# A change to a kernel

A Trainium2 kernel in Tile for eight cores. Each change is traced through the code before it is run; then its result is given, and at the end why.

## The inputs

From the reference program:

~~~python
kernel_name = 'mk_decoder_postln_d1_seqx_r8_98181a'
~~~

The reference program's inputs, by name, type and shape, before any split over the cores:

~~~text
x: bfloat16 [16, 128, 128]
ctx_1024: bfloat16 [16, 128, 128]
L0_attn_Wq: bfloat16 [128, 128]
L0_attn_bq: bfloat16 [128]
L0_attn_Wk: bfloat16 [128, 128]
L0_attn_bk: bfloat16 [128]
L0_attn_Wv: bfloat16 [128, 128]
L0_attn_bv: bfloat16 [128]
L0_attn_Wo: bfloat16 [128, 128]
L0_attn_bo: bfloat16 [128]
L0_attn_rel_k: bfloat16 [41, 8]
L0_attn_rel_v: bfloat16 [41, 8]
L0_xattn_Wq: bfloat16 [128, 128]
L0_xattn_bq: bfloat16 [128]
L0_xattn_Wk: bfloat16 [128, 128]
L0_xattn_bk: bfloat16 [128]
L0_xattn_Wv: bfloat16 [128, 128]
L0_xattn_bv: bfloat16 [128]
L0_xattn_Wo: bfloat16 [128, 128]
L0_xattn_bo: bfloat16 [128]
L0_ffn_router_w: bfloat16 [128, 8]
L0_ffn_router_b: bfloat16 [8]
L0_ffn_sw1: bfloat16 [128, 256]
L0_ffn_sb1: bfloat16 [256]
L0_ffn_sw2: bfloat16 [256, 128]
L0_ffn_sb2: bfloat16 [128]
L0_ffn_rw1: bfloat16 [8, 128, 256]
L0_ffn_rb1: bfloat16 [8, 256]
L0_ffn_rw2: bfloat16 [8, 256, 128]
L0_ffn_rb2: bfloat16 [8, 128]
~~~

## The kernel

This version passes the check below.

~~~python
import concourse.bass as bass
from concourse import mybir
BF = mybir.dt.bfloat16
F32 = mybir.dt.float32
I32 = mybir.dt.int32
ACTF = mybir.ActivationFunctionType
ALU = mybir.AluOpType
EN = mybir.EngineType
WARM = {'xT_p': 5, 'S1_0': 1, 'x1T_p_1': 1, 'XO_0': 1, 'OT_pb_1': 3}
KVX_BANK, WR_BANK = 1, 0
EPS = 1e-5
ORDER = """
WTv WTvc a.S1 WoR qB0c qB2c v a.E1 a.S2 vSa qB1c c.S3 a.E2 c.S0 c.E3 Wo2 c.E0 c.S1 Wo2c0 WTx c.E1 Wo2c1 a.S0
ctxc a.S3 WTxc a.E0 c.S2 a.E3 c.R0 a.R0 c.E2 c.rn0 a.R1 a.rn0 a.V a.rn1 a.rn2 a.rn3 c.V a.nA0 a.rn4 a.nA1 c.R1
a.p1 c.nA0 c.rn1 a.tA c.nA1 a.r1 a.oA:A c.rn2 c.rn3 WR c.rn4 a.ro1 kvx srw WRh a.l1_0 WRl a.l1_1 a.M0 a.l1_2
kXc a.l1_3 c.tA a.l1_4 vxc c.p1 a.l1_5 c.oA:V c.r1 a.l1_6 a.l1_7 c.ro1 a.T1 c.M0 a.t1 a.M1 c.l1_0 a.M3 a.xq
c.l1_1 c.M1 c.l1_2 a.qx c.l1_3 a.X013 c.l1_4 a.M2 c.l1_5 a.e1 c.l1_6 a.X2 c.l1_7 a.e3 c.T1 c.M3 c.t1 a.e0
a.lg1 c.xq a.e2 c.qx a.O0 a.O1 a.O3 a.p2 a.O2 c.X013 a.nB0 c.M2 a.nB1 c.e0 c.X2 a.tB c.e3 a.hb0 a.oB:V c.O0
c.e2 c.lg1 a.ro2 a.hb1 c.e1 a.l2_0 a.lg2 c.p2 a.l2_1 a.l2_2 tbl a.g0 c.O1 a.l2_3 c.O3 c.O2 a.l2_4 c.nB0 a.l2_5
c.nB1 chk1 a.l2_6 c.tB a.l2_7 c.hb0 c.oB:A a.g1 a.T2 a.g2 c.ro2 c.lg2 a.t2 c.hb1 a.th c.l2_0 a.h0 a.g3 c.l2_1
a.h1 a.w0 c.g0 a.G0 c.l2_2 a.w1 chk2 c.l2_3 a.w2 c.l2_4 a.G1 chk3 a.hb2 c.l2_5 a.h2 a.w3 c.l2_6 a.w4 a.hb3
c.l2_7 a.G2 a.wb c.g1 c.g2 a.wT c.T2 c.g3 c.th a.hb4 a.gs0 a.h4 a.wTc:A a.h3 c.t2 a.gs1 a.G4 a.yp c.h0 a.G3
c.w0 a.gs2 a.d0 c.w1 a.d1 c.G0 a.gs4 a.d2 c.w2 a.gs3 c.h1 c.w3 c.hb2 c.w4 c.G1 c.h2 c.wb c.G2 c.wT c.hb3 c.gs1
c.wTc:A c.hb4 c.h3 c.gs2 c.yp c.h4 c.gs0 c.G3 a.d3 a.d4 c.d0 c.G4 c.gs3 c.d1 c.d2 c.gs4 a.l3_0 c.d3 c.d4
a.l3_1 a.l3_2 a.l3_3 a.l3_4 a.l3_5 a.l3_6 a.l3_7
"""
SAFE = """
S0 E0 S1 E1 S2 E2 S3 E3 R0 R1 V rn0 rn1 rn2 rn3 rn4 nA0 nA1 p1 r1 tA oA ro1 l1_0 l1_1 l1_2 l1_3 l1_4 l1_5 l1_6
l1_7 T1 t1 xq qx M0 M1 M3 M2 X013 X2 e0 e1 e3 e2 O0 O1 O3 O2 nB0 nB1 p2 tB oB ro2 lg1 lg2 l2_0 l2_1 l2_2 l2_3
l2_4 l2_5 l2_6 l2_7 T2 t2 g0 g1 g2 g3 th w0 w1 w2 w3 w4 wb wT wTc hb0 h0 G0 gs0 hb1 h1 G1 gs1 hb2 h2 G2 gs2
hb3 h3 G3 gs3 hb4 h4 G4 gs4 yp d0 d1 d2 d3 d4 l3_0 l3_1 l3_2 l3_3 l3_4 l3_5 l3_6 l3_7
"""
LO, HI = 1e-25, 1e25
SCALE = 8.0 ** -0.5
ALL = [list(range(8))]
def input_shard_spec():
    s = (("core_a", "core_b", "hbm"), None, None)
    return {"x": s, "ctx_1024": s}
def V(t, p0, np_, off, dims):
    pst = t.ap[0][0]
    return bass.AP(t.tensor, t.offset + p0 * pst + off, [[pst, np_]] + [list(d) for d in dims])
def kernel(tc, ins, outs):
    nc = tc.nc
    out = outs[0][:, :, :]
    g_ = lambda k: ins[k][tuple(slice(None) for _ in ins[k].shape)]
    A = "L0_attn_"
    X = "L0_xattn_"
    FF = "L0_ffn_"
    sb = tc.alloc_tile_pool(name="sb", bufs=1)
    dr = tc.alloc_tile_pool(name="dr", bufs=1, space=bass.MemoryType.DRAM)
    psp = tc.alloc_tile_pool(name="ps", bufs=1, space=bass.MemoryType.PSUM)
    def st(shape, dt, name):
        return sb.tile(shape, dt, name=name)
    def mm(o, lhsT, rhs, start, stop):
        nc.tensor.matmul(o, lhsT=lhsT, rhs=rhs, start=start, stop=stop, skip_group_check=True)
    ones = st([128, 512], BF, "ones")
    def ps(shape, dt, bank, name):
        t = psp.tile([128, 512], F32, offset=bank * 2048, name=name)
        for _ in range(WARM.get(name, 0)):
            mm(t[:], ones[:, 0:128], ones[:], True, True)
        v = t[:] if dt == F32 else t[:].bitcast(dt)
        n = 1
        for k in shape[1:]:
            n *= k
        v = v[0:shape[0], 0:n]
        if len(shape) > 2:
            names = "abcd"[:len(shape) - 1]
            v = v.rearrange(f"p ({' '.join(names)}) -> p {' '.join(names)}", **dict(zip(names, shape[1:])))
        return v
    sy, gp, ve, sc = nc.sync, nc.gpsimd, nc.vector, nc.scalar
    AX = mybir.AxisListType.X
    col = lambda k: g_(k).rearrange("(n o) -> n o", o=1)
    bc = lambda k: g_(k).rearrange("(o n) -> o n", o=1).to_broadcast([128, g_(k).shape[0]])
    xt = st([128, 2, 128], BF, "xt")
    ctxt = st([128, 2, 128], BF, "ctxt")
    W = st([128, 8, 128], BF, "W")
    bcol = st([128, 5], BF, "bcol")
    bbc = st([128, 4, 128], BF, "bbc")
    relk_in = st([41, 8], BF, "relk_in")
    V2 = st([128, 128, 9], BF, "V2")
    rw_in = st([128, 8], BF, "rw_in")
    rbb_in = st([128, 8], BF, "rbb_in")
    rw = st([128, 8], BF, "rw")
    rbb = st([128, 8], BF, "rbb")
    WR = st([128, 2, 8], BF, "WR")
    srw = st([128, 8], F32, "srw")
    b1p = st([128, 128], BF, "b1p")
    rb2p = st([128, 128], BF, "rb2p")
    w1 = st([128, 9, 256], BF, "w1")
    w2 = st([128, 9, 2, 128], BF, "w2")
    relv = dr.tile([255, 9], BF, name="relv")
    rv = g_(A + "rel_v")
    ident = st([128, 128], BF, "ident")
    m16 = st([128, 16], F32, "m16")
    M16 = st([128, 16, 64], BF, "M16")
    m4 = st([128, 4], F32, "m4")
    mj = st([128, 4], F32, "mj")
    mb = st([128, 2], F32, "mb")
    mneg = st([128, 128], BF, "mneg")
    vx = st([128, 2, 16, 9], BF, "vx")
    vS = st([128, 2, 16, 9], BF, "vS")
    wgtP = [st([128, 128], BF, f"wgtP{u}") for u in range(2)]
    def prologue_loads():
        ve.memset(ones[:], 1.0)
        gp.memset(ident[:], 1.0)
        gp.affine_select(out=ident[:], in_=ident[:], pattern=[[-1, 128]], compare_op=ALU.is_equal,
                         fill=0.0, base=0, channel_multiplier=1)
        gp.memset(m16[:], 1.0)
        gp.affine_select(out=m16[:], in_=m16[:], pattern=[[-8, 16]], compare_op=ALU.is_ge,
                         fill=0.0, base=0, channel_multiplier=1)
        gp.affine_select(out=m16[:], in_=m16[:], pattern=[[8, 16]], compare_op=ALU.is_ge,
                         fill=0.0, base=7, channel_multiplier=-1)
        sy.dma_start(out=xt[:], in_=g_("x").rearrange("b q e -> q b e"))
        sc.dma_start(out=W[:, 0, :], in_=g_(A + "Wq"))
        sy.dma_start(out=W[:, 1, :], in_=g_(A + "Wk"))
        sc.dma_start(out=relk_in[:], in_=g_(A + "rel_k"))
        sy.dma_start(out=bcol[:, 0:1], in_=col(A + "bq"))
        sy.dma_start(out=bcol[:, 1:2], in_=col(A + "bk"))
        sy.dma_start(out=W[:, 2, :], in_=g_(A + "Wv"))
        sy.dma_start(out=W[:, 3, :], in_=g_(A + "Wo"))
        gp.dma_start(out=relv[107:148, 0:8], in_=rv)
        gp.dma_start(out=relv[0:107, 0:8], in_=rv[0:1, :].to_broadcast([107, 8]))
        gp.dma_start(out=relv[148:255, 0:8], in_=rv[40:41, :].to_broadcast([107, 8]))
        gp.dma_start(out=relv[:, 8:9].rearrange("r o -> o r"), in_=ones[0:1, 0:255])
        sy.dma_start(out=bbc[:, 0, :], in_=bc(A + "bv"))
        sy.dma_start(out=ctxt[:], in_=g_("ctx_1024").rearrange("b q e -> q b e"))
        sy.dma_start(out=W[:, 5, :], in_=g_(X + "Wk"))
        sy.dma_start(out=W[:, 6, :], in_=g_(X + "Wv"))
        sy.dma_start(out=W[:, 4, :], in_=g_(X + "Wq"))
        sy.dma_start(out=W[:, 7, :], in_=g_(X + "Wo"))
        ve.tensor_copy(out=M16[:], in_=V(m16, 0, 128, 0, [[1, 16], [0, 64]]))
        ve.tensor_reduce(out=m4[:], in_=m16[:].rearrange("p (a i) -> p i a", i=4), axis=AX, op=ALU.add)
        for s in range(4):
            ve.tensor_reduce(out=mj[:, s:s + 1], in_=m16[:, 4 * (3 - s):4 * (3 - s) + 4], axis=AX, op=ALU.add)
        ve.tensor_reduce(out=mb[:], in_=m16[:].rearrange("p (a b c) -> p b a c", b=2, c=2),
                         axis=mybir.AxisListType.XY, op=ALU.add)
    def late_loads():
        gp.memset(b1p[:], 0.0)
        gp.memset(rb2p[:], 0.0)
        gp.memset(mneg[:], 0.0)
        gp.affine_select(out=mneg[:], in_=mneg[:], pattern=[[1, 128]], compare_op=ALU.is_ge,
                         fill=-1e30, base=0, channel_multiplier=-1)
        gp.memset(vS[:], 1.0)
        gp.dma_start(out=bbc[:, 1, :], in_=bc(A + "bo"))
        gp.dma_start(out=bcol[:, 2:3], in_=col(X + "bq"))
        gp.dma_start(out=bcol[:, 3:4], in_=col(X + "bk"))
        gp.dma_start(out=bbc[:, 2, :], in_=bc(X + "bv"))
        gp.dma_start(out=bcol[:, 4:5], in_=col(X + "bo"))
        gp.dma_start(out=bbc[:, 3, :], in_=bc(X + "bo"))
        gp.memset(vx[:], 1.0)
        for u in range(2):
            gp.memset(wgtP[u][:], 0.0)
            gp.memset(wgtP[u][:, 8:9], 1.0)
        sy.dma_start(out=V2[:].rearrange("k q d -> k (q d)"),
                     in_=bass.AP(relv.tensor, relv.offset, [[9, 128], [1, 128 * 9]]))
        sy.dma_start(out=rw_in[:], in_=g_(FF + "router_w"))
        sy.dma_start(out=rbb_in[:], in_=bc(FF + "router_b"))
        gp.tensor_scalar(out=rw[:], in0=rw_in[:], scalar1=-0.5, scalar2=None, op0=ALU.mult)
        gp.tensor_scalar(out=rbb[:], in0=rbb_in[:], scalar1=-0.5, scalar2=None, op0=ALU.mult)
        sy.dma_start(out=b1p[0:16, :], in_=g_(FF + "rb1").rearrange("e (c n) -> (e c) n", c=2))
        sy.dma_start(out=b1p[16:18, :], in_=g_(FF + "sb1").rearrange("(c n) -> c n", c=2))
        sy.dma_start(out=rb2p[0:8, :], in_=g_(FF + "rb2"))
        sy.dma_start(out=rb2p[8:9, :], in_=g_(FF + "sb2").rearrange("(o n) -> o n", o=1))
        sy.dma_start(out=w1[:, 8, :], in_=g_(FF + "sw1"))
        rw1 = g_(FF + "rw1").rearrange("e d h -> d e h")
        rw2 = g_(FF + "rw2").rearrange("e (c h) d -> h e c d", c=2)
        for k in range(2):
            s_ = slice(4 * k, 4 * k + 4)
            sy.dma_start(out=w1[:, s_, :], in_=rw1[:, s_, :])
        sy.dma_start(out=w2[:, 8, :, :], in_=g_(FF + "sw2").rearrange("(c h) d -> h c d", c=2))
        for e in range(8):
            sy.dma_start(out=w2[:, e, :, :], in_=rw2[:, e])
    xT = st([128, 2, 128], BF, "xT")
    WT = st([128, 8, 128], BF, "WT")
    relk = st([41, 16, 8], BF, "relk")
    relp = st([128, 256], BF, "relp")
    kS = st([128, 2, 128], BF, "kS")
    qT = st([128, 2, 2, 64], BF, "qT")
    qB = st([128, 2, 16, 2, 64], BF, "qB")
    q_p = [None, None]
    def proj_self():
        xT_p = ps([128, 2, 128], BF, 0, "xT_p")
        for b in range(2):
            nc.tensor.transpose(xT_p[:, b, :], xt[:, b, :], ident[:])
        ve.tensor_copy(out=xT[:], in_=xT_p[:])
        ve.tensor_copy(out=relk[:], in_=V(relk_in, 0, 41, 0, [[0, 16], [1, 8]]))
        WTa_p = ps([128, 2, 128], BF, 1, "WTa_p")
        nc.tensor.transpose(WTa_p[:, 0, :], W[:, 0, :], ident[:])
        sc.copy(out=WT[:, 0, :], in_=WTa_p[:, 0, :])
        relp_p = ps([128, 41], F32, 2, "relp_p")
        mm(relp_p[:], relk[:].rearrange("r h d -> r (h d)"), ident[0:41, 0:41], True, True)
        ve.tensor_copy(out=relp[:, 107:148], in_=relp_p[:])
        nc.tensor.transpose(WTa_p[:, 1, :], W[:, 1, :], ident[:])
        sc.copy(out=WT[:, 1, :], in_=WTa_p[:, 1, :])
        for u in range(2):
            q_p[u] = ps([128, 2, 64], F32, 4 + u, f"q_p{u}")
            mm(q_p[u][:], WT[:, 0, :], V(xT, 0, 128, u, [[128, 2], [2, 64]]), True, True)
        k_p = ps([128, 2, 128], F32, 6, "k_p")
        mm(k_p[:].rearrange("p b q -> p (b q)"), WT[:, 1, :], xT[:].rearrange("e b q -> e (b q)"), True, True)
        sc.activation(kS[:], k_p[:], ACTF.Identity, bias=bcol[:, 1:2])
        gp.tensor_copy(out=relp[:, 0:107], in_=relp[:, 107:108].to_broadcast([128, 107]))
        gp.tensor_copy(out=relp[:, 148:256], in_=relp[:, 147:148].to_broadcast([128, 108]))
    def q_bias(u):
        ve.tensor_scalar(out=qT[:, u], in0=q_p[u][:], scalar1=bcol[:, 0:1], scalar2=None, op0=ALU.add)
    def q_block(u, i):
        ve.tensor_tensor(out=V(qB, 0, 128, 2048 * u + 32 * i, [[128, 16], [64, 2], [1, 32]]),
                         in0=V(qT, 0, 128, 128 * u + 32 * i, [[0, 16], [64, 2], [1, 32]]),
                         in1=V(M16, 0, 128, 32 * i, [[64, 16], [0, 2], [1, 32]]), op=ALU.mult)
    def prep_v():
        t = ps([128, 2, 128], BF, 6, "WTv_p")
        for i in range(2):
            nc.tensor.transpose(t[:, i, :], W[:, 2 + i, :], ident[:])
        yield
        sc.copy(out=WT[:, 2:4, :], in_=t[:])
        yield
        v_p = ps([128, 2, 128], F32, 7, "v_p")
        for b in range(2):
            mm(v_p[:, b, :], xT[:, b, :], WT[:, 2, :], b == 0, True)
        yield
        ve.tensor_tensor(out=vS[:, :, :, 0:8], in0=v_p[:].rearrange("p b (h d) -> p b h d", d=8),
                         in1=V(bbc, 0, 128, 0, [[0, 2], [8, 16], [1, 8]]), op=ALU.add)
        yield
    WoR = st([128, 8, 8, 16], BF, "WoR")
    Wo2 = st([128, 8, 2, 128], BF, "Wo2")
    def prep_wo():
        sc.copy(out=WoR[:], in_=V(W, 0, 128, 3 * 128, [[1, 8], [0, 8], [8, 16]]))
        yield
        t = ps([128, 8, 128], BF, 6, "Wo2_p")
        for d in range(8):
            nc.tensor.transpose(t[:, d, :], WoR[:, d].rearrange("p a h -> p (a h)"), ident[:])
        yield
        for b in range(2):
            ve.tensor_scalar(out=Wo2[:, :, b, :], in0=t[:], scalar1=mb[:, b:b + 1], scalar2=None, op0=ALU.mult)
            yield
    ctxT = st([128, 2, 128], BF, "ctxT")
    kX = st([128, 2, 128], BF, "kX")
    def prep_x_T():
        t = ps([128, 6, 128], BF, 4, "WTx_p")
        for b in range(2):
            nc.tensor.transpose(t[:, b, :], ctxt[:, b, :], ident[:])
        for i in (1, 2, 0, 3):
            nc.tensor.transpose(t[:, 2 + i, :], W[:, 4 + i, :], ident[:])
        yield
        sc.copy(out=ctxT[:], in_=t[:, 0:2])
        yield
        sc.copy(out=WT[:, 4:8, :], in_=t[:, 2:6])
        yield
    def prep_x():
        t2 = ps([128, 2, 2, 128], F32, KVX_BANK, "kvx_p")
        mm(t2[:, 0].rearrange("p b q -> p (b q)"), WT[:, 5, :], ctxT[:].rearrange("e b q -> e (b q)"), True, True)
        mm(t2[:, 1], ident[:], V(bbc, 0, 128, 256, [[0, 2], [1, 128]]), False, False)
        for b in range(2):
            mm(t2[:, 1, b, :], ctxT[:, b, :], WT[:, 6, :], False, True)
        yield
        sc.activation(kX[:], t2[:, 0], ACTF.Identity, bias=bcol[:, 3:4])
        yield
        sc.copy(out=vx[:, :, :, 0:8], in_=t2[:, 1].rearrange("p b (h d) -> p b h d", d=8))
        yield
    WR_t = [None]
    def prep_router():
        t = WR_t[0] = ps([128, 2, 8], F32, WR_BANK, "WR_p")
        mm(t[:, 0], W[:, 7, :], rw[:], True, False)
        mm(t[:, 1], ones[:, 0:128], rw[:], False, True)
        yield
        sc.copy(out=WR[:, 0], in_=t[:, 0])
        yield
        ve.tensor_tensor(out=WR[:, 1], in0=t[:, 0], in1=WR[:, 0], op=ALU.subtract)
        yield
    def prep_srw():
        sc.copy(out=srw[:], in_=WR_t[0][:, 1])
        yield
    class Unit:
        def __init__(s, u, sfx=""):
            s.u, s.sfx, s.b0 = u, sfx + str(u), 0 if sfx else 4 * u
            s.P = s.st([128, 64, 32], BF, "P")
            s.PX = s.st([128, 4, 4, 64, 2], BF, "PX")
            s.G = s.st([128, 18, 128], BF, "G")
            s.Gs = s.st([128, 16, 128], BF, "Gs")
            s.safe = bool(sfx)
            s.S, s.B, s.XS, s.h, s.gens = {}, {}, {}, {}, {}
        def step(s, n, e="V"):
            cp = cp_a if e == "A" else cp_v
            k = int(n[-1]) if n[-1].isdigit() else None
            f = n.rstrip("0123456789")
            one = {"S": s.scores, "E": s.sexp, "R": s.rel_mm, "M": s.xmask, "e": s.xexp, "O": s.xo,
                   "hb": s.h_bias, "h": s.h_mm, "G": s.gelu, "gs": s.gs, "d": s.down}
            gen = {"rn": s.rel_norm, "nA": lambda: s.norm(s.O, "a"), "nB": lambda: s.norm(s.XO, "b"),
                   "l1_": s.ln1, "l2_": s.ln2, "l3_": s.ln3, "g": s.router1, "w": s.router2}
            fun = {"V": s.val_mm, "p1": s.r1_pre, "r1": s.r1_rel, "tA": lambda: s.on_T(0, "a"), "oA": lambda: s.on_cp("a", cp),
                   "ro1": lambda: s.r_out(3), "T1": s.x1_T, "t1": s.x1_cp, "xq": s.xq, "qx": s.qx,
                   "X013": lambda: s.xs([0, 1, 3]), "X2": lambda: s.xs([2]), "p2": s.r2_pre,
                   "tB": lambda: s.on_T(1, "b"), "oB": lambda: s.on_cp("b", cp), "ro2": lambda: s.r_out(7),
                   "lg1": s.router_mm1, "lg2": s.router_mm2, "T2": s.x2_T, "t2": s.x2_cp, "th": s.tanh,
                   "wb": s.wb_mm, "wT": s.wT_mm, "wTc": lambda: s.wT_cp(cp), "yp": s.y_pre}
            if n in fun:
                fun[n]()
            elif f in one:
                one[f](k)
            else:
                if f not in s.gens:
                    s.gens[f] = gen[f]()
                next(s.gens[f])
        def st(s, shape, dt, name):
            return st(shape, dt, name + "_" + s.sfx)
        def ps(s, shape, dt, k, name):
            return ps(shape, dt, s.b0 + k, name + "_" + s.sfx)
        def scores(s, j):
            u = s.u
            S = s.S[j] = s.ps([128, 16, 32], F32, j, f"S{j}")
            for b in range(2):
                mm(V(S, 0, 128, 16 * b, [[1, 16], [32, 16]]), kS[:, b, :], qB[:, u, :, b, 16 * j:16 * j + 16], b == 0, False)
            for qq in range(16):
                q = 2 * (16 * j + qq) + u
                mm(S[:, qq, :], relp[:, 127 - q:255 - q], V(qB, 0, 128, 2048 * u + 16 * j + qq, [[64, 2], [128, 16]]),
                   False, qq == 15)
        def sexp(s, j):
            s.exp(s.P[:, 16 * j:16 * j + 16, :], s.S[j])
        def exp(s, out, S):
            if not s.safe:
                sc.activation(out, S[:], ACTF.Exp, scale=SCALE)
                return
            n = s.n = getattr(s, "n", 0) + 1
            Sb = s.st([128, 512], BF, f"Sb{n}")
            Sf = V(S, 0, 128, 0, [[1, 512]])
            ve.tensor_copy(out=Sb[:], in_=Sf)
            t = ps([128, 4, 128], BF, 4, f"tp{n}_" + s.sfx)
            mx = s.st([128, 4], BF, f"mx{n}")
            for k in range(4):
                nc.tensor.transpose(t[:, k], Sb[:, 128 * k:128 * k + 128], ident[:])
            ve.tensor_reduce(out=mx[:], in_=t[:], axis=AX, op=ALU.max)
            t2 = ps([128, 4, 128], BF, 5, f"tm{n}_" + s.sfx)
            for k in range(4):
                nc.tensor.transpose(t2[:, k], mx[:, k:k + 1].to_broadcast([128, 128]), ident[:])
            mb_ = s.st([128, 512], BF, f"mb{n}")
            ve.tensor_copy(out=mb_[:], in_=V(t2, 0, 128, 0, [[1, 512]]))
            D = s.st([128, 512], F32, f"D{n}")
            ve.tensor_tensor(out=D[:], in0=Sf, in1=mb_[:], op=ALU.subtract)
            dims = [[x[0], x[1]] for x in S.ap[1:]]
            sc.activation(out, V(D, 0, 128, 0, dims), ACTF.Exp, scale=SCALE)
        def rel_mm(s, k):
            s.B[k] = s.ps([128, 8, 4, 9], F32, k, f"B{k}")
            for g in range(8):
                mm(s.B[k][:, g], s.P[:, 32 * k + 4 * g:32 * k + 4 * g + 4, :].rearrange("k q m -> k (q m)"),
                   V(V2, 0, 128, 9 * (121 - s.u - 64 * k - 8 * g), [[18, 4], [1, 9]]), g == 0, True)
        def rel_norm(s):
            rB = s.st([128, 16], F32, "rB")
            s.Bn = s.st([128, 64, 8], BF, "Bn")
            rm = s.st([128, 4, 16], F32, "rm")
            for k in range(2):
                ve.reciprocal(out=rB[:, 8 * k:8 * k + 8], in_=s.B[k][:, :, 0, 8])
                yield
            ve.tensor_tensor(out=rm[:], in0=V(rB, 0, 128, 0, [[0, 4], [1, 16]]),
                             in1=V(mj, 0, 128, 0, [[1, 4], [0, 16]]), op=ALU.mult)
            yield
            for k in range(2):
                ve.tensor_tensor(out=V(s.Bn, 0, 128, 256 * k + 24, [[-8, 4], [32, 8], [1, 8]]),
                                 in0=V(s.B[k], 0, 128, 0, [[9, 4], [36, 8], [1, 8]]),
                                 in1=V(rm, 0, 128, 8 * k, [[16, 4], [1, 8], [0, 8]]), op=ALU.mult)
                yield
        def val_mm(s):
            s.O = s.ps([128, 16, 2, 9], F32, 2, "O")
            for h in range(16):
                mm(s.O[:, h], V(s.P, 0, 128, h, [[16, 128]]), vS[:, :, h, :], h == 0, h == 15)
        def norm(s, O, tag):
            i = 2 * s.u + (tag == "b")
            rO = s.st([128, 16], F32, "rO" + tag) if s.safe else rall[:, i]
            ve.reciprocal(out=rO[:], in_=O[:, :, 0, 8])
            yield
            s.On = s.st([128, 2, 16, 8], BF, "On" + tag)
            ve.tensor_tensor(out=s.On[:], in0=V(O, 0, 128, 0, [[9, 2], [18, 16], [1, 8]]),
                             in1=V(rO, 0, 128, 0, [[0, 2], [1, 16], [0, 8]]), op=ALU.mult)
            yield
        def r1_pre(s):
            u = s.u
            s.r = s.ps([128, 128], F32, 3, "r1")
            mm(s.r[:], ident[:], bbc[:, 1, :], True, False)
            for b in range(2):
                mm(s.r[64 * b:64 * b + 64], V(xT, 0, 128, 128 * b + u, [[2, 64]]), ident[:], False, False)
        def r1_rel(s):
            for d in range(8):
                for b in range(2):
                    mm(s.r[64 * b:64 * b + 64], V(s.Bn, 0, 128, d, [[8, 64]]), Wo2[:, d, b, :], False, False)
        def on_T(s, bank, tag):
            s.OT_p = s.ps([128, 2, 128], BF, bank, "OT_p" + tag)
            for b in range(2):
                nc.tensor.transpose(s.OT_p[:, b], s.On[:, b].rearrange("p h d -> p (h d)"), ident[:])
        def on_cp(s, tag, cp):
            s.OT = s.st([128, 2, 64], BF, "OT" + tag)
            cp(out=s.OT[:], in_=V(s.OT_p, 0, 128, 0, [[129, 2], [2, 64]]))
        def r_out(s, w):
            mm(s.r[:], s.OT[:].rearrange("p b q -> p (b q)"), WT[:, w, :], False, True)
        def ln(s, dst, tag):
            r = s.r
            stats = s.st([128, 6], F32, "st" + tag)
            mv = s.mv = s.st([128, 2], F32, "mv" + tag)
            ve.bn_stats(out=stats[:], in_=r[:])
            yield
            ve.bn_aggr(out=mv[:], in_=stats[:])
            yield
            vv = s.st([128, 1], F32, "ve" + tag)
            w = s.st([128, 1], F32, "w" + tag)
            a = s.rstd = s.st([128, 1], F32, "a" + tag)
            ve.tensor_scalar(out=vv[:], in0=mv[:, 1:2], scalar1=EPS, scalar2=64.0 / 9.0, op0=ALU.add, op1=ALU.mult)
            yield
            ve.tensor_scalar(out=w[:].bitcast(I32), in0=vv[:].bitcast(I32), scalar1=-0.5, scalar2=float(0x5F3759DF),
                             op0=ALU.mult, op1=ALU.add)
            yield
            ve.scalar_tensor_tensor(out=a[:], in0=w[:], scalar=vv[:], in1=w[:], op0=ALU.mult, op1=ALU.mult)
            yield
            ve.scalar_tensor_tensor(out=a[:], in0=a[:], scalar=-10.0 / 3.0, in1=a[:], op0=ALU.add, op1=ALU.mult)
            yield
            ve.scalar_tensor_tensor(out=a[:], in0=a[:], scalar=5.0, in1=w[:], op0=ALU.add, op1=ALU.mult)
            yield
            ve.tensor_scalar(out=dst, in0=r[:], scalar1=mv[:, 0:1], scalar2=a[:], op0=ALU.subtract, op1=ALU.mult)
            yield
        def ln1(s):
            s.x1 = s.st([128, 128], BF, "x1")
            return s.ln(s.x1[:], "a")
        def x1_T(s):
            s.x1T_p = s.ps([128, 128], BF, 2, "x1T_p")
            nc.tensor.transpose(s.x1T_p[:], s.x1[:], ident[:])
        def x1_cp(s):
            s.x1T = s.st([128, 128], BF, "x1T")
            ve.tensor_copy(out=s.x1T[:], in_=s.x1T_p[:])
        def xq(s):
            s.xq_p = s.ps([128, 128], F32, 2, "xq_p")
            mm(s.xq_p[:], WT[:, 4, :], s.x1T[:], True, True)
        def qx(s):
            s.qX = s.st([128, 4, 128], BF, "qX")
            ve.scalar_tensor_tensor(out=s.qX[:], in0=V(s.xq_p, 0, 128, 0, [[0, 4], [1, 128]]), scalar=bcol[:, 2:3],
                                    in1=V(m4, 0, 128, 0, [[1, 4], [0, 128]]), op0=ALU.add, op1=ALU.mult)
        def xmask(s, g):
            s.XS[g] = s.ps([128, 2, 4, 64], F32, g, f"XS{g}")
            mm(s.XS[g][:], ident[:], V(mneg, 0, 128, s.u, [[0, 8], [2, 64]]), True, False)
        def xs(s, gs):
            for g in gs:
                pr = slice(32 * g, 32 * g + 32)
                for b in range(2):
                    mm(s.XS[g][:, b], kX[pr, b, :], s.qX[pr, :, 64 * b:64 * b + 64], False, b == 1)
        def xexp(s, g):
            s.exp(V(s.PX, 0, 128, 512 * g, [[1, 2], [128, 4], [2, 64]]), s.XS[g])
        def xo(s, g):
            if g == 0:
                s.XO = s.ps([128, 16, 2, 9], F32, 0, "XO")
            for h in range(4 * g, 4 * g + 4):
                mm(s.XO[:, h], s.PX[:, g, h % 4].rearrange("k q b -> k (q b)"), vx[:, :, h, :], h == 0, False)
        def r2_pre(s):
            s.r = s.ps([128, 128], F32, 2, "r2")
            mm(s.r[:], ident[:], bbc[:, 3, :], True, False)
            mm(s.r[:], ident[:], s.x1[:], False, False)
        def ln2(s):
            s.x2 = s.st([128, 128], BF, "x2")
            return s.ln(s.x2[:], "b")
        def x2_T(s):
            s.x2T_p = s.ps([128, 128], BF, 2, "x2T_p")
            nc.tensor.transpose(s.x2T_p[:], s.x2[:], ident[:])
        def x2_cp(s):
            s.x2T = s.st([128, 128], BF, "x2T")
            ve.tensor_copy(out=s.x2T[:], in_=s.x2T_p[:])
        def router_mm1(s):
            s.lg = s.ps([128, 8], F32, 3, "lg")
            mm(s.lg[:], s.x1T[:], rw[:], True, False)
            mm(s.lg[:], V(bcol, 0, 128, 4, [[0, 128]]), rw[:], False, False)
        def router_mm2(s):
            for k in range(2):
                mm(s.lg[:], s.OT[:].rearrange("p b q -> p (b q)"), WR[:, k], False, k == 1)
        def router1(s):
            lg = s.st([128, 8], F32, "lgs")
            ve.scalar_tensor_tensor(out=lg[:], in0=srw[:], scalar=s.mv[:, 0:1], in1=s.lg[:], op0=ALU.mult, op1=ALU.subtract)
            yield
            ve.scalar_tensor_tensor(out=lg[:], in0=lg[:], scalar=s.rstd[:], in1=rbb[:], op0=ALU.mult, op1=ALU.subtract)
            yield
            s.m8 = s.st([128, 8], F32, "m8")
            ve.max(out=s.m8[:], in_=lg[:])
            s.lg = lg
            yield
            s.mk = s.st([128, 8], F32, "mk")
            ve.tensor_scalar(out=s.mk[:], in0=s.lg[:], scalar1=s.m8[:, 1:2], scalar2=None, op0=ALU.is_ge)
            yield
        def tanh(s):
            s.th = s.st([128, 8], F32, "th")
            sc.activation(s.th[:], s.lg[:], ACTF.Tanh, scale=-1.0, bias=s.m8[:, 0:1])
        def router2(s):
            th, mk = s.th, s.mk
            om = s.st([128, 8], F32, "om")
            ve.tensor_scalar(out=om[:], in0=th[:], scalar1=-1.0, scalar2=-1.0, op0=ALU.mult, op1=ALU.add)
            yield
            ve.reciprocal(out=om[:], in_=om[:])
            yield
            ex = s.st([128, 8], F32, "ex")
            sm = s.st([128, 1], F32, "sm")
            ve.scalar_tensor_tensor(out=ex[:], in0=th[:], scalar=-1.0, in1=om[:], op0=ALU.add, op1=ALU.mult,
                                    accum_out=sm[:])
            yield
            ve.reciprocal(out=sm[:], in_=sm[:])
            yield
            ve.scalar_tensor_tensor(out=wgtP[s.u][:, 0:8], in0=ex[:], scalar=sm[:], in1=mk[:], op0=ALU.mult, op1=ALU.mult)
            yield
        def wb_mm(s):
            s.wb = s.ps([128, 8, 128], BF, 2, "wb_p")
            w = wgtP[s.u]
            for e in range(8):
                nc.tensor.transpose(s.wb[:, e, :], w[:, e:e + 1].to_broadcast([128, 128]), ident[:])
        def wT_mm(s):
            s.wT_p = s.ps([128, 128], BF, 3, "wT_p")
            nc.tensor.transpose(s.wT_p[:], wgtP[s.u][:], ident[:])
        def wT_cp(s, cp):
            s.wT = s.st([128, 128], BF, "wT")
            cp(out=s.wT[:], in_=s.wT_p[:])
        CH = [[16, 17, 0, 1], [2, 3, 4, 5], [6, 7, 8, 9], [10, 11, 12, 13], [14, 15]]
        def h_bias(s, k):
            c = s.CH[k]
            s.h[k] = s.ps([128, 4, 128], F32, k % 2, f"h{k}")
            if k == 0:
                mm(s.h[k][:, 0:2], b1p[:], V(ident, 0, 128, 16, [[1, 2], [0, 128]]), True, False)
                mm(s.h[k][:, 2:4], b1p[:], V(ident, 0, 128, 0, [[1, 2], [0, 128]]), False, False)
            else:
                mm(s.h[k][:, 0:len(c)], b1p[:], V(ident, 0, 128, c[0], [[1, len(c)], [0, 128]]), True, False)
        def h_mm(s, k):
            c = s.CH[k]
            for i, n in enumerate(c):
                mm(s.h[k][:, i, :], w1[:, n // 2, 128 * (n % 2):128 * (n % 2) + 128], s.x2T[:], False, i == len(c) - 1)
        def gelu(s, k):
            c = s.CH[k]
            if k == 0:
                sc.activation(s.G[:, 16:18], s.h[k][:, 0:2], ACTF.Gelu)
                sc.activation(s.G[:, 0:2], s.h[k][:, 2:4], ACTF.Gelu)
            else:
                sc.activation(s.G[:, c[0]:c[0] + len(c)], s.h[k][:, 0:len(c)], ACTF.Gelu)
        def gs(s, k):
            c = s.CH[k][2:] if k == 0 else s.CH[k]
            n, e, m = c[0], c[0] // 2, len(c) // 2
            ve.tensor_tensor(out=s.Gs[:, n:n + 2 * m].rearrange("p (e c) t -> p e c t", c=2),
                             in0=s.G[:, n:n + 2 * m].rearrange("p (e c) t -> p e c t", c=2),
                             in1=V(s.wb, 0, 128, 128 * e, [[128, m], [0, 2], [1, 128]]), op=ALU.mult)
        def y_pre(s):
            s.r = s.ps([128, 128], F32, 3, "y")
            mm(s.r[:], ident[:], s.x2[:], True, False)
            mm(s.r[:], s.wT[:], rb2p[:], False, False)
        def down(s, k):
            for n in s.CH[k]:
                e, c = divmod(n, 2)
                mm(s.r[:], (s.G if e == 8 else s.Gs)[:, n, :], w2[:, e, c, :], False, n == 15)
        def ln3(s):
            return s.ln(fin[:, s.u, :], "c")
    fin = st([128, 2, 128], BF, "fin")
    rall = st([128, 4, 16], F32, "rall")
    rck = st([128, 2, 64], F32, "rck")
    rok = st([128, 64], BF, "rok")
    flag = st([1, 2], F32, "flag")
    flagi = st([1, 1], I32, "flagi")
    def check1():
        rf = rall[:].rearrange("p a h -> p (a h)")
        gp.tensor_scalar(out=rck[:, 0], in0=rf, scalar1=LO, scalar2=None, op0=ALU.is_ge)
        gp.tensor_scalar(out=rck[:, 1], in0=rf, scalar1=HI, scalar2=None, op0=ALU.is_le)
        gp.tensor_tensor(out=rok[:], in0=rck[:, 0], in1=rck[:, 1], op=ALU.mult)
    def check2():
        chk[0] = ps([128, 64], F32, 7, "chk_p")
        mm(chk[0], ones[:, 0:128], rok[:], True, True)
    def check3():
        ve.tensor_reduce(out=flag[:, 0:1], in_=chk[0][0:1], axis=AX, op=ALU.min)
        ve.tensor_scalar(out=flagi[:], in0=flag[:, 0:1], scalar1=127.5, scalar2=None, op0=ALU.is_ge)
    chk = [None]
    def fallback():
        for u in range(2):
            s = Unit(u, "z")
            for n in SAFE.split():
                s.step(n)
    def act_table(func):
        t = st([128, 1], F32, "tbl")
        sc.activation(t[:], m16[:, 0:1], func)
    cp_a = lambda out, in_: sc.copy(out=out, in_=in_)
    cp_v = lambda out, in_: ve.tensor_copy(out=out, in_=in_)
    with tc.manual_schedule(engines={EN.PE, EN.Activation, EN.DVE, EN.Pool, EN.SP}):
        prologue_loads()
        proj_self()
        q_bias(0)
        q_block(0, 0)
        q_block(0, 1)
        late_loads()
        units = {"a": Unit(0), "c": Unit(1)}
        c = units["c"]
        gv, gw, gt, gx, gr, gs_ = prep_v(), prep_wo(), prep_x_T(), prep_x(), prep_router(), prep_srw()
        shared = {"qB0c": lambda: q_bias(1), "qB1c": lambda: q_block(1, 0), "qB2c": lambda: q_block(1, 1), "srw": lambda: next(gs_),
                  "tbl": lambda: act_table(ACTF.Gelu), "chk1": check1, "chk2": check2, "chk3": check3}
        for g, names in ((gv, "WTv WTvc v vSa"), (gw, "WoR Wo2 Wo2c0 Wo2c1"), (gt, "WTx ctxc WTxc"),
                         (gx, "kvx kXc vxc"), (gr, "WR WRh WRl")):
            for n in names.split():
                shared[n] = lambda g=g: next(g)
        for n in ORDER.split():
            n, _, e = n.partition(":")
            if n in shared:
                shared[n]()
            else:
                units[n[0]].step(n[2:], e or "V")
        ok = nc.values_load(flagi[0:1, 0:1], engines=[EN.PE, EN.Activation, EN.DVE])
        with tc.If(ok > 0) as cmp:
            for _ in c.ln3():
                pass
        with cmp.Else():
            fallback()
    every = st([128, 8, 2, 128], BF, "every")
    with tc.collective(replica_groups=ALL, shared_outs=[every[:]], sems=1) as cc:
        (recv,) = cc.sems
        cc.remote_dma_broadcast_einops(every[:].rearrange("p r u d -> p r (u d)"), fin[:].rearrange("p u d -> p (u d)"),
                                       remote_sem=recv, repeat="R p f -> S p R f")
        cc.wait_inc(recv, 16, acquire=[every[:]])
    for b in range(2):
        (nc.sync, nc.scalar)[b].dma_start(out=out.rearrange("(r b) (q u) d -> b q r (u d)", b=2, u=2)[b],
                                          in_=every[64 * b:64 * b + 64].rearrange("q r u d -> q r (u d)"))
    psp.release()
    dr.release()
    sb.release()
~~~

## The check

Each version is built for the chip and then run in the instruction-level simulator with its race detector on. The run must end, and the outputs must be finite and agree with the reference within bounds. A version can fail by a data race, a semaphore race, a deadlock, NaN or inf, wrong values, a read of memory that it has not written, or a refusal by the build. The simulator fills memory that was never written with NaN and refuses most reads of bytes that still belong to an earlier tile. Tile gives a tile its slot at its first write; tiles of one tag take their slots in the order in which the code first writes them, while other ready work may be reordered; a deadlock over slots is found when the kernel is built. The race detector takes semaphore waits and drains, with what follows from them, as order. Queue order serves between TensorE's matmuls and transposes, except in the row-tile case below; on another engine it does not order a compute instruction's write after an earlier compute instruction's read, whatever the distance. It also counts as data races, when nothing orders them, two engines on one PSUM bank and 32-partition quadrant, reads included; two matmuls from different row tiles of one tiling mode into one bank and quadrant; and two Pool instructions in which different Q7 cores both read or both write the same 16 partitions, the cores being counted from each operand's start partition. A wait on an engine's compute instruction covers its earlier compute instructions. Most reads of SBUF or PSUM bytes last written under another tensor's name are refused, padding included.

## Change 1, to the kernel above

~~~diff
--- before.py
+++ after.py
@@ -6,26 +6,26 @@
 ACTF = mybir.ActivationFunctionType
 ALU = mybir.AluOpType
 EN = mybir.EngineType
-WARM = {'xT_p': 5, 'S1_0': 1, 'x1T_p_1': 1, 'XO_0': 1, 'OT_pb_1': 3}
+WARM = {'xT_p': 5, 'WTv_p': 1, 'x1T_p_1': 1, 'OT_pb_1': 3}
 KVX_BANK, WR_BANK = 1, 0
 EPS = 1e-5
 ORDER = """
-WTv WTvc a.S1 WoR qB0c qB2c v a.E1 a.S2 vSa qB1c c.S3 a.E2 c.S0 c.E3 Wo2 c.E0 c.S1 Wo2c0 WTx c.E1 Wo2c1 a.S0
-ctxc a.S3 WTxc a.E0 c.S2 a.E3 c.R0 a.R0 c.E2 c.rn0 a.R1 a.rn0 a.V a.rn1 a.rn2 a.rn3 c.V a.nA0 a.rn4 a.nA1 c.R1
-a.p1 c.nA0 c.rn1 a.tA c.nA1 a.r1 a.oA:A c.rn2 c.rn3 WR c.rn4 a.ro1 kvx srw WRh a.l1_0 WRl a.l1_1 a.M0 a.l1_2
-kXc a.l1_3 c.tA a.l1_4 vxc c.p1 a.l1_5 c.oA:V c.r1 a.l1_6 a.l1_7 c.ro1 a.T1 c.M0 a.t1 a.M1 c.l1_0 a.M3 a.xq
-c.l1_1 c.M1 c.l1_2 a.qx c.l1_3 a.X013 c.l1_4 a.M2 c.l1_5 a.e1 c.l1_6 a.X2 c.l1_7 a.e3 c.T1 c.M3 c.t1 a.e0
-a.lg1 c.xq a.e2 c.qx a.O0 a.O1 a.O3 a.p2 a.O2 c.X013 a.nB0 c.M2 a.nB1 c.e0 c.X2 a.tB c.e3 a.hb0 a.oB:V c.O0
-c.e2 c.lg1 a.ro2 a.hb1 c.e1 a.l2_0 a.lg2 c.p2 a.l2_1 a.l2_2 tbl a.g0 c.O1 a.l2_3 c.O3 c.O2 a.l2_4 c.nB0 a.l2_5
-c.nB1 chk1 a.l2_6 c.tB a.l2_7 c.hb0 c.oB:A a.g1 a.T2 a.g2 c.ro2 c.lg2 a.t2 c.hb1 a.th c.l2_0 a.h0 a.g3 c.l2_1
-a.h1 a.w0 c.g0 a.G0 c.l2_2 a.w1 chk2 c.l2_3 a.w2 c.l2_4 a.G1 chk3 a.hb2 c.l2_5 a.h2 a.w3 c.l2_6 a.w4 a.hb3
-c.l2_7 a.G2 a.wb c.g1 c.g2 a.wT c.T2 c.g3 c.th a.hb4 a.gs0 a.h4 a.wTc:A a.h3 c.t2 a.gs1 a.G4 a.yp c.h0 a.G3
-c.w0 a.gs2 a.d0 c.w1 a.d1 c.G0 a.gs4 a.d2 c.w2 a.gs3 c.h1 c.w3 c.hb2 c.w4 c.G1 c.h2 c.wb c.G2 c.wT c.hb3 c.gs1
-c.wTc:A c.hb4 c.h3 c.gs2 c.yp c.h4 c.gs0 c.G3 a.d3 a.d4 c.d0 c.G4 c.gs3 c.d1 c.d2 c.gs4 a.l3_0 c.d3 c.d4
-a.l3_1 a.l3_2 a.l3_3 a.l3_4 a.l3_5 a.l3_6 a.l3_7
+WoR WTv a.S0 qB0c WTvc qB2c a.S3 a.E0 qB1c Wo2 a.E3 v WTx Wo2c1 a.S2 ctxc vSa WTxc a.S1 Wo2c0 a.E2 c.S3 a.E1
+c.S1 c.E3 a.R0 a.R1 c.E1 c.S0 a.rn0 a.rn1 a.rn2 c.S2 a.rn3 c.E0 a.rn4 a.V c.E2 c.R0 c.R1 a.nA0 c.V c.rn0 a.nA1
+c.rn1 c.rn2 a.tA c.rn3 a.r1 c.nA0 a.oA:A c.rn4 c.nA1 a.ro1 WR c.tA a.l1_0 WRh c.r1 srw c.oA:A a.l1_1 WRl
+a.l1_2 a.l1_3 a.l1_4 a.l1_5 a.l1_6 a.M0 a.l1_7 c.M0 c.ro1 a.T1 c.M1 a.t1 kvx c.l1_0 a.xq a.M3 c.l1_1 kXc a.qx
+vxc c.l1_2 a.M1 c.l1_3 a.X013 c.l1_4 a.M2 c.l1_5 a.e0 c.l1_6 a.X2 c.l1_7 a.e1 c.T1 a.O0 c.M3 c.t1 a.e3 a.O1
+c.xq a.e2 c.qx a.lg1 a.O3 a.p2 a.O2 c.X013 a.nB0 c.M2 a.nB1 c.e0 c.X2 a.tB c.e1 a.hb0 a.oB:V c.O0 c.e3 a.ro2
+a.lg2 a.hb1 a.l2_0 c.e2 c.O1 c.O3 a.l2_1 c.lg1 a.l2_2 tbl a.g0 c.O2 a.l2_3 c.p2 a.l2_4 c.nB0 a.l2_5 c.nB1 chk1
+a.l2_6 c.tB a.l2_7 c.hb0 c.oB:A a.g1 a.T2 a.g2 c.lg2 c.ro2 a.t2 c.hb1 a.th a.g3 c.l2_0 a.h1 a.w0 a.h0 c.l2_1
+a.w1 a.G1 c.l2_2 c.g0 c.l2_3 a.w2 chk2 c.l2_4 a.G0 a.w3 a.hb3 c.l2_5 a.w4 c.l2_6 a.h3 chk3 a.wT a.hb2 c.l2_7
+a.G3 a.h2 a.wTc:V c.g1 c.T2 a.wb a.G2 c.t2 c.g2 c.h1 c.g3 c.th a.gs3 c.h0 c.G1 a.hb4 a.gs0 a.h4 a.gs2 a.yp
+a.d0 c.G0 c.w0 a.gs1 c.hb3 c.h3 a.G4 c.w1 a.d1 c.w2 c.G3 c.w3 a.d2 a.gs4 c.w4 c.hb2 c.h2 c.wb c.G2 c.wT a.d3
+c.gs1 c.wTc:A a.d4 c.hb4 c.gs0 c.yp c.h4 c.gs2 c.d0 c.G4 c.gs3 c.d1 a.l3_0 c.d2 c.gs4 c.d3 a.l3_1 c.d4
 """
+TAIL = "a.l3_2 a.l3_3 c.l3_0 a.l3_4 c.l3_1 a.l3_5 c.l3_2 a.l3_6 c.l3_3 a.l3_7 c.l3_4 c.l3_5 c.l3_6 c.l3_7"
 SAFE = """
-S0 E0 S1 E1 S2 E2 S3 E3 R0 R1 V rn0 rn1 rn2 rn3 rn4 nA0 nA1 p1 r1 tA oA ro1 l1_0 l1_1 l1_2 l1_3 l1_4 l1_5 l1_6
+S0 E0 S1 E1 S2 E2 S3 E3 R0 R1 V rn0 rn1 rn2 rn3 rn4 nA0 nA1 r1 tA oA ro1 l1_0 l1_1 l1_2 l1_3 l1_4 l1_5 l1_6
 l1_7 T1 t1 xq qx M0 M1 M3 M2 X013 X2 e0 e1 e3 e2 O0 O1 O3 O2 nB0 nB1 p2 tB oB ro2 lg1 lg2 l2_0 l2_1 l2_2 l2_3
 l2_4 l2_5 l2_6 l2_7 T2 t2 g0 g1 g2 g3 th w0 w1 w2 w3 w4 wb wT wTc hb0 h0 G0 gs0 hb1 h1 G1 gs1 hb2 h2 G2 gs2
 hb3 h3 G3 gs3 hb4 h4 G4 gs4 yp d0 d1 d2 d3 d4 l3_0 l3_1 l3_2 l3_3 l3_4 l3_5 l3_6 l3_7
@@ -286,7 +286,7 @@
                    "hb": s.h_bias, "h": s.h_mm, "G": s.gelu, "gs": s.gs, "d": s.down}
             gen = {"rn": s.rel_norm, "nA": lambda: s.norm(s.O, "a"), "nB": lambda: s.norm(s.XO, "b"),
                    "l1_": s.ln1, "l2_": s.ln2, "l3_": s.ln3, "g": s.router1, "w": s.router2}
-            fun = {"V": s.val_mm, "p1": s.r1_pre, "r1": s.r1_rel, "tA": lambda: s.on_T(0, "a"), "oA": lambda: s.on_cp("a", cp),
+            fun = {"V": s.val_mm, "r1": s.r1_rel, "tA": lambda: s.on_T(0, "a"), "oA": lambda: s.on_cp("a", cp),
                    "ro1": lambda: s.r_out(3), "T1": s.x1_T, "t1": s.x1_cp, "xq": s.xq, "qx": s.qx,
                    "X013": lambda: s.xs([0, 1, 3]), "X2": lambda: s.xs([2]), "p2": s.r2_pre,
                    "tB": lambda: s.on_T(1, "b"), "oB": lambda: s.on_cp("b", cp), "ro2": lambda: s.r_out(7),
@@ -370,13 +370,12 @@
             ve.tensor_tensor(out=s.On[:], in0=V(O, 0, 128, 0, [[9, 2], [18, 16], [1, 8]]),
                              in1=V(rO, 0, 128, 0, [[0, 2], [1, 16], [0, 8]]), op=ALU.mult)
             yield
-        def r1_pre(s):
+        def r1_rel(s):
             u = s.u
             s.r = s.ps([128, 128], F32, 3, "r1")
             mm(s.r[:], ident[:], bbc[:, 1, :], True, False)
             for b in range(2):
                 mm(s.r[64 * b:64 * b + 64], V(xT, 0, 128, 128 * b + u, [[2, 64]]), ident[:], False, False)
-        def r1_rel(s):
             for d in range(8):
                 for b in range(2):
                     mm(s.r[64 * b:64 * b + 64], V(s.Bn, 0, 128, d, [[8, 64]]), Wo2[:, d, b, :], False, False)
@@ -595,8 +594,8 @@
                 units[n[0]].step(n[2:], e or "V")
         ok = nc.values_load(flagi[0:1, 0:1], engines=[EN.PE, EN.Activation, EN.DVE])
         with tc.If(ok > 0) as cmp:
-            for _ in c.ln3():
-                pass
+            for n in TAIL.split():
+                units[n[0]].step(n[2:])
         with cmp.Else():
             fallback()
     every = st([128, 8, 2, 128], BF, "every")
~~~

### Trace

**1. The diff, hunk by hunk.**
- `WARM`: drops `'S1_0'` and `'XO_0'`, adds `'WTv_p': 1` (bank 6).
- `ORDER`: rewritten; touches the issue order on PE, ACT and DVE and the reuse of all eight PSUM banks. It now ends after `a.l3_1` and `c.d4`.
- `TAIL`: new, holding `a.l3_2` to `a.l3_7` and `c.l3_0` to `c.l3_7`.
- `SAFE` and `fun`: `p1` is gone.
- `r1_pre` is folded into `r1_rel` (bank 3 for a, bank 7 for c).
- `If` body: runs `TAIL` instead of `c.ln3()`.

**2. WARM.** `mm(t[:], ones[:, 0:128], ones[:], True, True)` now fills bank 6 before the two `WTv` transposes. `ones` is memset first in `prologue_loads`. Bank 6 held `k_p`, whose reader `kS` is issued in `proj_self`. Did the removed warm-ups seed anything? `scores` starts with `b == 0` and `xo` with `h == 0`, each with start set. The Trainium skill's PSUM page says such a matmul clears the bits of the whole bank over the written quadrants, so later columns overwrite. Nothing depended on them.

**3. Preparation and scores.**
- `qB0c` reads `q_p1` in bank 5 before `c.S1` takes that bank. `qB2c` and `qB1c` both precede `c.S3`, the first c score.
- Bank 6 runs `WTv`, `WTvc`, `Wo2`, `Wo2c1`, `Wo2c0`, `c.S2`. The swapped names are one generator, so the first `next` still does b=0.
- Bank 7 runs `v`, `vSa`, `c.S3`; `v` follows `WTvc`, which writes `WT[:, 2]`.
- Bank 4 runs `WTx`, `ctxc`, `WTxc`, `c.S0`.

Each old tile has its last reader before the next writer.

**4. Relative values and first norm.** `a.R0` needs P of j=0,1 and `a.R1` of j=2,3; E0, E3, E2, E1 all precede them. `a.V` takes bank 2 after `a.E2`. `a.tA` takes bank 0 after `a.rn3`, the last read of B0, and after `a.nA1`. For c, E3, E1, E0, E2 precede `c.R0 c.R1`, and `c.rn3`, `c.rn4`, `c.nA1` precede `c.tA`.

**5. The merged `r1_rel`.** `a.r1` follows `a.rn4`, both Wo2 copies and `a.E3` (bank 3's last reader). It opens with `mm(s.r[:], ident[:], bbc[:, 1, :], True, False)` over 128 partitions, then two residual and sixteen Wo2 matmuls. That is the old content in the old order. `c.r1` follows `c.rn4`; `ro1` follows `oA` in both units. `SAFE` has `rn4` before `r1`, and `r1` before `ro1`, so the fallback's `s.r` also exists.

**6. WR in bank 0.** `WR` comes after `a.oA:A`, and its three readers come before `a.M0`. Their order changes: formerly `srw WRh ... WRl`, now `WRh`, `srw`, `WRl`. `WRl` on DVE reads `t[:, 0]` and `WR[:, 0]`, so it waits for `WRh`; `srw`, an ACT read of `WR_t[0][:, 1]`, is now issued after `WRh`. May ACT and DVE read bank 0 together? The skill's PSUM page says two engines reading one bank and quadrant collide. The RAW wait on `WRh` no longer covers `srw`. Both reads are of one tensor, `WR_p`, however, and Tile's bank tracker serializes any same-bank pair of two engines within a tensor. `WRl` therefore gets its own wait on `srw`. This is a closure by the framework rather than by the data.

**7. kvx in bank 1.** `kvx` is issued after `a.rn4`, B1's last reader. `kXc` and `vxc`, both on ACT, precede `a.M1`, which takes bank 1. `a.X013` follows `kXc`, `a.qx`, M0, M3 and M1. In `kvx` the biased half still runs with start False after a starting matmul in the same bank.

**8. Cross attention.**
- a: `a.T1`, `t1`, `xq`, `qx`, `M2`, `X2`, `e2`, `p2` succeed one another in bank 2. `e0` precedes `O0` (bank 0), `e1` precedes `O1` and `tB` (bank 1), `e3` precedes `lg1` (bank 3).
- c: `M0` follows `oA`; `M3` follows `l1_7`; e0, e1, e3, e2 precede O0, O1, O3, O2 respectively; `p2` follows `e2`; `lg1` follows `e3`.
- `xs` uses row tile g only in bank g of its unit, so no bank sees two 32-row tiles.

**9. LN2, router and check.** `a.g0` follows `l2_2` (mv is written at `l2_1`); `a.g1` follows `l2_7`. `c.g0` comes after `c.l2_2`, `c.g1` after `c.l2_7`. `chk1` follows `c.nB0`, so all 64 `rall` columns are written. `chk2` takes bank 7 after `c.g0`, the last reader of c's logits. `chk3` precedes `c.wT` in bank 7.

**10. FFN.** a's bank 1: `h1`, `G1`, `hb3`, `h3`, `G3`. Bank 0: `h0`, `G0`, `hb2`, `h2`, `G2`, `hb4`. `a.wT` follows `w4`, and `yp` follows `wTc:V`. `d0` follows `gs0`, `d1` `gs1`, `d2` `gs2`, `d3` `gs3`, `d4` `gs4`. c: `G1` before `hb3`, `G0` before `hb2`, `G2` before `hb4`; `w4` before `wb` and `wT`; `wTc:A` before `yp`; gs0, gs1, gs2, gs3, gs4 each before their `d`. All dependencies point backwards in program order, so the in-order engines form no cycle.

**11. TAIL.** `ln` has eight yields. Unit a consumes two outside and `l3_2` to `l3_7` inside; c consumes eight inside. `"l3_0".rstrip("0123456789")` gives `l3_`, a key of `gen`. No `StopIteration` arises. The bodies use DVE only, and DVE is in the engines of `values_load`. Together they write `fin[:, 0]` and `fin[:, 1]`; `fallback` writes both halves too, so the broadcast reads only written bytes on either path.

**12. A new relation across branches.** `y_0` in bank 3 is now last read inside the `If` (`a.l3_7`), while the `Else` reuses bank 3 through `S3_z0`, written by PE. Before, only `y_1` in bank 7 was read in the `If`, and the fallback uses banks 0 to 5. Could a PE wait in `Else` count a DVE instruction of the untaken branch? Tile generates the waits and treats each block as a discrete unit; how it balances counts across branches is not printed. `fin`, written in both branches, already forms such a pair, though on DVE alone. No printed line shows a failure.

**13. Weighing.** No bank or tile is overwritten before its last reader, and every operand is written before use. The riskiest new access is `WRl` against `srw` in bank 0, closed because both read `WR_p` and Tile orders same-bank pairs of two engines within a tensor. Next is the bank 3 reuse across branches. If one of them failed, a race in bank 0 would be the likeliest form. The version is expected to pass.

Verdict before the run: it passes the check (chance of passing: 75 in 100).

### Result

The version deadlocked.

~~~text
concourse.bass_interp.DeadlockException: Deadlock detected!
Tile S3_z0_1142 (needed by I-1143, InstMatmult from kernel.py::55) is waiting for a slot of tag 'offset=6144 bytes=2048 bufs=1 align_bytes=32' of pool 'ps' (bufs=1); all of that tag's slots are held by y_0_900.
If the tiles on a line above must be live at the same time, raise bufs= for their tag or give some of them another tag.
If tiles on the same bytes must be live at the same time, give one of them other bytes, for example with offset= or a larger ring window.
Core 0, ins I-1144, InstMatmult from kernel.py::55 deadlocked waiting for instruction I-1143, InstMatmult from kernel.py::55 to start in instruction I-1144
Core 0, ins I-1145, InstMatmult from kernel.py::55 deadlocked waiting for instruction I-1144, InstMatmult from kernel.py::55 to start in instruction I-1145
Core 0, ins I-1147, InstMatmult from kernel.py::55 deadlocked waiting for instruction I-1145, InstMatmult from concourse/kernels/
~~~

## Trying a fix

Step 12 met this pair but asked about wait counts; the fault is the slot. Offset 6144 is 3 * 2048, bank 3, with one slot. `a.yp` puts `y_0` there, and `TAIL` moves its last reader, `a.l3_7`, into the `If`. In the `Else`, `S3_z0` takes bank 3 again because `s.b0` is 0. The slot is still held, so I-1143 cannot start, and I-1144 and I-1145 wait behind it; the message is cut after I-1147. The fallback needs a bank whose tile is finished before the branch. Bank 7 holds `y_1`, also read in the `If`. Bank 6's `wb_1` is last read by `c.gs4`. Moving `y_0` there instead would block `c.wb`. Banks 0, 1, 2, 4 and 5 have no reader in the `If`.

~~~diff
--- before.py
+++ after.py
@@ -304,5 +304,5 @@
             return st(shape, dt, name + "_" + s.sfx)
         def ps(s, shape, dt, k, name):
-            return ps(shape, dt, s.b0 + k, name + "_" + s.sfx)
+            return ps(shape, dt, 6 if s.safe and k == 3 else s.b0 + k, name + "_" + s.sfx)
         def scores(s, j):
             u = s.u
~~~

All fallback tiles of bank 3, from `S3_z0` to `y_z1`, move to bank 6 in their old order, so none needs the slot of `y_0`. `TAIL` and both main units keep their banks, and no PSUM is added: every tile here is 2048 bytes. The fallback's transposes stay in banks 4 and 5. The remaining risk is a race in the new `ORDER` that the deadlock hid, such as the readers of `WR_p`. Chance of passing: 86 in 100.

The patched version passed the check.

The run confirms that moving the fallback's bank 3 tiles to bank 6 removes the deadlock; the patched version was not run on a chip. The patch cures the fault and gives up no part of the change. That the check ran the `Else` values is not shown. The forecast's "The fallback's transposes stay in banks 4 and 5" is false: only those in `exp` do, and `wT_p` moves to bank 6.

## Why change 1 failed

The rule that decides: a tile frees its slot only after all its accessors, and the `If` with its `Else` is scheduled as one unit, so a last read in the `If` of a tile written before the branch does not free the slot for the `Else`. That the release comes only after both arms is likely, not printed. Before the change `a.l3_7` stood in `ORDER`, ahead of the branch, and the only PSUM tile read in the arm was `y_1`, in a bank that the fallback leaves alone.

On a chip. The build stops while the instructions are being ordered, so no program exists and nothing reaches a chip.

The trace in hindsight. Step 12 reached the place: "`y_0` in bank 3 is now last read inside the `If` (`a.l3_7`), while the `Else` reuses bank 3 through `S3_z0`". It then asked only about wait counts and closed with "No printed line shows a failure." Whether the single slot is released between the arms was not asked. The code showed `bufs=1`, a fixed `offset=bank * 2048`, and a fallback that kept clear of bank 7.

The comparison with `fin` does not help: `fin` is one tile written in both arms, and no second tile asks for its slot.

Step 10's "the in-order engines form no cycle" covers instruction order, not a slot held across arms. Step 13 ranked `WRl` against `srw` as the riskiest access and expected a race if anything failed. The patched version keeps that pair and passed.

To carry over. When a change moves a tile's last read into one arm of an `If`, list every tile that the other arm places on the same bytes: with one slot per bank, the moved tile may still hold it there. Ask about the release of the slot, not only about the waits between the accesses.
